# Graph attention with layer norm and eight gated feed-forward experts

A Trainium2 kernel in raw Bass, and a series of changes to it. Each change is traced through the code, then its result is given.

Nodes are handled in tiles of `NT` = 125, two tiles to a `Pair`, and `over_stages` keeps three pairs `f`, `g` and `a` at different stages of one software pipeline. After a setup phase has stored the projected rows in `table`, the Pool engine gathers `TE` = 18 columns of source rows per tile into one of four slots of `gath`, using edge windows loaded by DMA. The tensor engine turns tiles, maps per-node terms to edges, sums messages and runs the expert layers, while the scalar engine does exponentials, square roots and copies out of PSUM, and the vector engine does scans, messages and norms. Each engine has its own instruction stream, and every order between engines, and between dependent instructions of one engine, comes from explicit semaphore counts, save that matmuls complete in program order. A separate path is taken when a flag in `plan_i` is above zero.

## The inputs

The reference program's inputs, by name, type and shape:

~~~text
x: float32 [6250, 256]
src: int32 [106250]
dst: int32 [106250]
edge_attr3_1x1: float32 [106250, 1, 1]
L0_gnn_W: float32 [256, 256]
L0_gnn_w_att_src: float32 [1, 4, 64]
L0_gnn_w_att_dst: float32 [1, 4, 64]
L0_ffn_Wr: float32 [256, 8]
L0_ffn_br: float32 [8]
L0_ffn_W1: float32 [8, 256, 256]
L0_ffn_b1: float32 [8, 256]
L0_ffn_g1: float32 [8, 256]
L0_ffn_be1: float32 [8, 256]
L0_ffn_m1: float32 [8, 256]
L0_ffn_v1: float32 [8, 256]
L0_ffn_W2: float32 [8, 256, 256]
L0_ffn_b2: float32 [8, 256]
L0_ffn_g2: float32 [8, 256]
L0_ffn_be2: float32 [8, 256]
L0_ffn_m2: float32 [8, 256]
L0_ffn_v2: float32 [8, 256]
L0_ffn_Wo: float32 [8, 256, 256]
L0_ffn_bo: float32 [8, 256]
~~~

## The kernel

This version passes the check below. Parts that the changes do not touch are left out, as marked.

~~~python
from contextlib import ExitStack
import concourse.bass as bass
from concourse import mybir
ALU = mybir.AluOpType
ACT = mybir.ActivationFunctionType
AX = mybir.AxisListType
F32 = mybir.dt.float32
I32 = mybir.dt.int32
U32 = mybir.dt.uint32
F32R = mybir.dt.float32r
BF16 = mybir.dt.bfloat16
P = 128
NT = 125
D = 256
KC = D // P
H = 4
DH = D // H
ROW = D + H
ROWX = ROW + H
TE = 18
WIN = P * TE
TH = TE * H
EX = 8
SLOPE = 0.2
LN_EPS = 1e-5
BN_EPS = 1e-3
BIG = 1e37
TINY = 1e-30
RING = 2
LOW_AT = 12
NORMS = 4
SLOTS = 4
WINS = 4
SEG = 2 * H
NATIVE = 3
ROWS_CUT = ((0, 112), (112, NT))
TS = TE + 1
CHUNKS = 4
TC = TE // 2
PARTS = 3
X_GROUPS = (0, 1, 2, 4, 6, 9, 12, 15, 18, 21, 25)
X_AFTER = {0: 5, 3: 6, 6: 7, 9: 8, 12: 9}
FT = 3
class Pair:
    def __init__(self, n):
        self.n, self.half, self.par = n, n // 2, n % 2
        self.win = n % WINS
    def begins(self, d):
        return self.n < d
    def within(self, count):
        return self.n < count
    def tile(self, u):
        return self.n * 2 + u
    def slot(self, u):
        return self.tile(u) % SLOTS
    def __add__(self, d):
        return Pair(self.n + d)
def over_pairs(lo, hi, body):
    for n in range(lo, hi):
        body(Pair(n))
def over_stages(pairs, first, body):
    first(Pair(0))
    for n in range(-1, pairs):
        body(*(Pair(n + d) if 0 <= n + d < pairs else None for d in range(3)))
class Plan:
    def __init__(self, logits, sums, shift_dst, bounds, onehots, residuals, turn, runs=None, low=True):
        self.logits, self.sums, self.shift_dst, self.bounds, self.onehots = logits, sums, shift_dst, bounds, onehots
        self.residuals, self.turn, self.runs, self.low = residuals, turn, runs, low
    def messages(self, s):
        if self.low or self.runs is None:
            return self.sums.get(s + 1, ())
        first = min(self.sums) - 1
        return ((0, 1), (2, 3))[s - first] if first <= s <= first + 1 else ()
SOON = ((2, (0,)), (3, (1,)), (4, (2,)), (5, (3,)))
STEADY = Plan(0, dict(SOON), 1, 3, {3: (0,), 4: (1,), 5: (2,), 6: (3,)}, {5: (0,), 6: (1,)}, 7)
PLANS = {0: Plan(0, dict(SOON), 1, 3, {3: (0,), 4: (1,), 5: (2,), 6: (3,)}, {5: (0,), 6: (1,)}, 6, low=False),
         1: Plan(3, {5: (0,), 6: (1, 2, 3)}, 4, 5, {6: (0,), 7: (1, 2, 3)}, {7: (0, 1)}, 8, runs=2, low=False),
         2: Plan(2, {4: (0, 1), 5: (2, 3)}, 3, 4, {5: (0, 1), 6: (2, 3)}, {5: (0,), 6: (1,)}, 7, runs=1, low=False)}
def plan_of(g):
    return PLANS.get(g.n, STEADY) if g is not None else STEADY
def late(g):
    return g is not None and plan_of(g).runs is not None
def before(f, s, steps):
    return (f, s - steps) if s >= steps else (f + -1, s - steps + EX)
class Chain:
    def __init__(self, eng, sem):
        self.eng, self.sem, self.base, self.count = eng, sem, 0, 0
    def start(self, base):
        self.base, self.count = base, 0
    def did(self, ins):
        ins.then_inc(self.sem, 1)
        self.count += 1
    def settle(self, alone=None):
        self.eng.wait_ge(self.sem, self.base + self.count)
        if alone is not None:
            self.eng.sem_inc(alone, 1)
def gnn_ffn_kernel(nc, x, src, dst, dist, W, att_src, att_dst, Wr, br, W1, b1, g1, be1, m1, v1, W2, b2, g2, be2,
                   m2, v2, Wo, bo, out):
    N = x.shape[0]
    E = src.shape[0]
    TILES = N // NT
    NP = TILES // 2
    EB = E // NT
    assert NP * 2 * NT == N and EB * NT == E and TILES + 1 <= P and NP >= 4
    EPAD = (-(E + WIN)) % P
    PADDED = E + WIN + EPAD
    with ExitStack() as ctx:
        def sb(name, shape, dt=F32):
            return ctx.enter_context(nc.sbuf_tensor(name, shape, dt))
        def bank(name):
            return ctx.enter_context(nc.psum_tensor(name, [P, 512], F32))
        def sem(name):
            return ctx.enter_context(nc.semaphore(name))
        table = nc.dram_tensor("table", [N, ROW], F32, kind="Internal").ap()
        src_pad = nc.dram_tensor("src_pad", [PADDED], I32, kind="Internal").ap()
        dst_pad = nc.dram_tensor("dst_pad", [PADDED + P], I32, kind="Internal").ap()
        dist_pad = nc.dram_tensor("dist_pad", [PADDED], F32, kind="Internal").ap()
        dst_low = nc.dram_tensor("dst_low", [PADDED], BF16, kind="Internal").ap()
        ident = sb("ident", [P, P])
        iota = sb("iota", [P, NT])
        base_i = sb("base_i", [P, TILES], I32)
        base = sb("base", [P, TILES])
        node_i = sb("node_i", [P, TILES], I32)
        node = sb("node", [P, TILES])
        ids_i = sb("ids_i", [P, TILES], I32)
        bound_i = sb("bound_i", [P, 1], I32)
        bound = sb("bound", [P, 1])
        ones = sb("ones", [P, P])
        eps_ln = sb("eps_ln", [P, 1])
        pad_fill = sb("pad_fill", [P, TE], I32)
        neg_fill = sb("neg_fill", [P, TE], I32)
        ids_low = sb("ids_low", [P, TILES], BF16)
        node_low = sb("node_low", [P, TILES])
# ... lines 134 to 144 left out
        edst_parts = sb("edst_parts", [P, PARTS, TILES * H], BF16)
        plan_i = sb("plan_i", [1, P + 1], I32)
        gath = sb("gath", [P, SLOTS, TE, ROW])
        onehot = sb("onehot", [P, CHUNKS, TC, NT], F32R)
        msg_hi = sb("msg_hi", [P, TC, ROW], F32R)
        msg_lo = sb("msg_lo", [P, TC, ROW], F32R)
        onehot_t = sb("onehot_t", [P, 2, WIN], BF16)
        src_win = sb("src_win", [P, WINS, 2, TE], U32)
        dst_win = sb("dst_win", [P, WINS, 2, TE], I32)
        dist_win = sb("dist_win", [P, WINS, 2, TE])
        x_res = sb("x_res", [P, RING, 2, D])
# ... lines 156 to 178 left out
        rexp = sb("rexp", [P, 2, EX])
        rmax = sb("rmax", [P, 2])
        rsum = sb("rsum", [P, 2])
        rinv = sb("rinv", [P, 2])
        gate = sb("gate", [P, RING, 2, EX])
        gate_t = sb("gate_t", [4 * EX, 2, NT], F32R)
        gate_parts = sb("gate_parts", [P, 2, 4, EX], F32R)
        h1 = sb("h1", [P, 2, KC, 2, NT])
        h2 = sb("h2", [P, 2, KC, 2, NT])
        beat = sb("beat", [P, NT], I32)
        bankA, bankB, bankC = bank("bankA"), bank("bankB"), bank("bankC")
        wgt = bankC[:, 512 - 2 * TH:512].rearrange("p (t h) -> p t h", h=H)
        rel = bankC[:, 256:256 + RING * 2 * TE].rearrange("p (r u t) -> p r u t", r=RING, u=2)
        bankE = [bank("bankE0"), bank("bankE1")]
        bankH1, bankH2, bankY = bank("bankH1"), bank("bankH2"), bank("bankY")
        attn_in, small_in, pads_src = sem("attn_in"), sem("small_in"), sem("pads_src")
        weights_in = sem("weights_in")
        consts = sem("consts")
        dve_step = sem("dve_step")
# ... lines 198 to 206 left out
            sem("p_all"), sem("p_in"), sem("p_first"), sem("p_coarse"), sem("p_block"), sem("p_fetched"), sem("p_row"),
            sem("p_flag"), sem("p_ready"))
        setup_done = sem("setup_done")
        passed = sem("passed")
        win_in = [sem(f"win_in{i}") for i in range(WINS)]
        x_in = [sem("x_in0"), sem("x_in1")]
        dst_low_in = [sem("dst_low_in0"), sem("dst_low_in1")]
        win_first, low_first = sem("win_first"), sem("low_first")
        low_ready, low_stored = sem("low_ready"), sem("low_stored")
        rested = sem("rested")
        rows_in = [sem(f"rows_in{i}") for i in range(SLOTS)]
        esrc_kept, rel_ready = sem("esrc_kept"), sem("rel_ready")
        bounds_turned, bounds_kept = sem("bounds_turned"), sem("bounds_kept")
        runs_ready, runs_turned, carry_ready, carry_back = (
            sem("runs_ready"), sem("runs_turned"), sem("carry_ready"), sem("carry_back"))
        onehot_ready, onehotT_ready, edge_done, ed_ready, parts_ready = (
            sem("onehot_ready"), sem("onehotT_ready"), sem("edge_done"), sem("ed_ready"), sem("parts_ready"))
        logit_ready, ex_ready, msg_ready, hi_ready, lo_ready, agg_done = (
            sem("logit_ready"), sem("ex_ready"), sem("msg_ready"), sem("hi_ready"), sem("lo_ready"), sem("agg_done"))
        var_ready, std_ready, xn_ready, xT_done, xT_ready = (
# ... lines 227 to 235 left out
        table2 = nc.dram_tensor("table2", [N, ROW], F32, kind="Internal").ap()
        CH = -(-E // P)
        gp_rows = gath[:, 0, 0, :]
        gp_acc = gath[:, 0, 1, :]
        gp_res = gath[:, 0, 2, :]
        gp_dst_row = gath[:, 1, 0, 0:P].bitcast(I32)
        gp_away = gath[:, 1, 1, 0:P]
        gp_val = gath[:, 1, 2:4, :].rearrange("p a c -> p (a c)")[:, 0:H * P].rearrange("p (h e) -> p h e", h=H)
# ... lines 244 to 248 left out
        gp_src = sb("gp_src", [P, 1], U32)
        gp_dst = sb("gp_dst", [P, 1], I32)
        gp_dist = sb("gp_dist", [P, 1])
        gp_rel = sb("gp_rel", [P, 1])
# ... lines 253 to 261 left out
        MAX_STEPS, SUM_STEPS, TILE_STEPS = 3, 5, 5
        def general(eng, path):
            eng.wait_ge(p_ready, 1)
            flag = eng.value_load(plan_i[0:1, P:P + 1], min_val=0, max_val=2 * P)
            with eng.If(flag > 0):
                path()
        xnt = x1
        bn_cols = xn[:].rearrange("p u d -> p (u d)")[:, 0:2 * 5 * EX * KC].rearrange("p (l k c) -> p l k c", l=2, k=5)
        edst_rest = z[:].rearrange("p k c -> p (k c)")[:, 0:TILES * H]
        low_i = ed[:].rearrange("p s t -> p (s t)")[:, 0:2 * TILES].bitcast(I32).rearrange("p (k a) -> p k a", k=2)
        prep = onehot_t[:].rearrange("p u w -> p (u w)").bitcast(F32)
        setup = gath[:].rearrange("p r t c -> p (r t c)")
        x_first = x_res
        XALL = SLOTS * TE * ROW - (NP - 2) * 2 * D
        x_all = setup[:, XALL:SLOTS * TE * ROW]
        taken = 0
        def area(size):
            nonlocal taken
            taken += size
            assert taken <= XALL
            return setup[:, taken - size:taken]
        ft_rows = area(FT * 2 * ROW).rearrange("p (r u c) -> p r u c", r=FT, u=2)
        dst_all, dst_prev, blk = (area(EB).bitcast(I32) for _ in range(3))
        scr = area(EB)
        dst_and, dst_bf = prep[:, 0:EB].bitcast(I32), prep[:, EB:EB + EB // 2].bitcast(BF16)
        iota_i = prep[:, 1280:1280 + NT].bitcast(I32)
        wx = h2[:].rearrange("p b c u n -> p (b c u n)")[:, 0:KC * ROWX].rearrange("p (k c) -> p k c", k=KC)
        bn_rows = area(2 * P).rearrange("p (l c) -> p l c", l=2)
# ... lines 290 to 292 left out
        h1_flat = h1[:].rearrange("p b c u n -> p (b c u n)")[0:4 * EX, :]
        bo_four, bo_low, bo_i = h1_flat[:, 0:D], h1_flat[:, D:2 * D], h1_flat[:, 2 * D:2 * D + 2].bitcast(I32)
        bo_high = onehot[:, 1, :, :].rearrange("p t n -> p (t n)")[0:4 * EX, 0:D]
        J = TILES + 1
# ... lines 297 to 304 left out
        PER_WIN = 16 * 6
        PER_ROWS = 16 * TE
# ... lines 307 to 314 left out
        def load_window(eng, g):
            for u in range(2):
                first = eng.value_load(plan_i[0:1, bass.ds(g.tile(u), 1)], min_val=0, max_val=E)
                for buf, dram, off in ((src_win, src_pad.bitcast(U32), 0), (dst_win, dst_pad, 1), (dist_win, dist_pad, 0)):
                    eng.dma_start(buf[:, g.win, u, :], dram[bass.ds(first + off, WIN)].rearrange("(p t) -> p t", t=TE)
                                  ).then_inc(win_first if g.begins(1) else win_in[g.win], 16)
        def window_here(eng, g):
            if g.begins(1):
                eng.wait_ge(win_first, PER_WIN)
            else:
                eng.wait_ge(win_in[g.win], (g.n // WINS + (g.win > 0)) * PER_WIN)
        def load_low(eng, a, u):
            first = eng.value_load(plan_i[0:1, bass.ds(a.tile(u), 1)], min_val=0, max_val=E)
            eng.dma_start(onehot_t[:, u, :], dst_low[bass.ds(first, WIN)].rearrange("(a t) -> a t", a=1).broadcast_to([P, WIN])
                          ).then_inc(low_first if a.begins(1) else dst_low_in[u], 16)
        @block.sync
        def _(sp):
# ... lines 332 to 336 left out
            def store_rows(g):
                sp.wait_ge(t_kept, g.n * 2 + 2)
                for p0, p1 in ROWS_CUT:
                    sp.dma_start(table_pairs[g.n, p0:p1], ft_rows[p0:p1, g.n % FT, :, :]).then_inc(t_stored[g.n % FT], 16)
                if g.n in X_AFTER:
                    load_x(sp, X_AFTER[g.n])
# ... lines 343 to 348 left out
            def load_weights():
                for buf, dram in ((w1, W1), (w2, W2), (wo, Wo)):
                    for q in range(4):
                        sp.dma_start(buf[:, q * 4:q * 4 + 4, :], dram.rearrange("e (c k) n -> k (e c) n", k=P)[:, q * 4:q * 4 + 4, :]
                                     ).then_inc(weights_in, 16)
            def all_stored(eng):
                for r in range(FT):
                    eng.wait_ge(t_stored[r], 32 * len(range(r, NP, FT)))
# ... lines 357 to 378 left out
            def load_res(g):
                sp.dma_start(x_res[0:NT, g.par, :, :], x_pairs[g.n]).then_inc(x_in[g.par], 16)
            def load_dst_low(a, u):
                sp.wait_ge(edge_done, a.tile(u) - 1)
                load_low(sp, a, u)
            def store(f):
                sp.wait_ge(y_added, f.n * EX + EX)
                sp.dma_start(out_pairs[f.n], x1[0:NT, f.par, :, :]).then_inc(out_stored[f.par], 16)
# ... lines 387 to 390 left out
            def first(a):
                load_dst_low(a + 1, 0)
                load_dst_low(a + 1, 1)
                load_weights()
            def body(f, g, a):
                if g is not None and (g + WINS).within(NP):
                    sp.wait_ge(msg_ready, g.n * CHUNKS + 1)
                    load_window(sp, g + WINS)
                if f is not None and not f.begins(1):
                    store(f + -1)
                if a is not None and (a + 1).within(NP):
                    load_dst_low(a + 1, 0)
                if g is not None and (g + 2).within(NP):
                    sp.wait_ge(xn_ready, g.n * 2 + 2)
                    load_res(g + 2)
                if a is not None and (a + 1).within(NP):
                    load_dst_low(a + 1, 1)
# ... lines 408 to 412 left out
        def _(pool):
# ... lines 414 to 419 left out
            pool.wait_ge(consts, 3)
            pool.affine_select(out=ident[:], in_=ident[:], compare_op=ALU.is_equal, fill=0.0, base=0,
                               pattern=[[1, P]], channel_multiplier=-1).then_inc(consts, 1)
            pool.iota(iota_i[:], [[1, NT]], base=0, channel_multiplier=0).then_inc(consts, 1)
            pool.iota(base_i[:], [[NT, TILES]], base=0, channel_multiplier=0).then_inc(consts, 1)
            pool.iota(node_i[:], [[NT, TILES]], base=0, channel_multiplier=1).then_inc(consts, 1)
            pool.iota(ids_i[:], [[1, TILES]], base=0, channel_multiplier=TILES).then_inc(consts, 1)
            pool.iota(bound_i[:], [[1, 1]], base=0, channel_multiplier=NT).then_inc(consts, 1)
            pool.iota(bo_i, [[EX, 2]], base=0, channel_multiplier=1).then_inc(consts, 1)
            pool.dma_start(wr[:], Wr.rearrange("(c k) e -> k c e", k=P)).then_inc(small_in, 16)
            pool.dma_start(br_all[:], br.rearrange("(a e) -> a e", a=1).broadcast_to([P, EX])).then_inc(small_in, 16)
# ... lines 431 to 440 left out
            pool.dma_start(src_pad[E:E + WIN].rearrange("(a b) -> a b", a=P), pad_fill[:, 0:TE]).then_inc(pads_src, 16)
            pool.dma_start(dist_pad[E:E + WIN].rearrange("(a b) -> a b", a=P).bitcast(I32), pad_fill[:, 0:TE]).then_inc(pads_src, 16)
            pool.dma_start(dst_pad[1 + E:1 + E + WIN].rearrange("(a b) -> a b", a=P), neg_fill[:, 0:TE]).then_inc(pads_src, 16)
            pool.dma_start(dst_pad[0:1].rearrange("(a b) -> a b", a=1), neg_fill[0:1, 0:1]).then_inc(pads_src, 16)
# ... lines 445 to 475 left out
                    pool.nop().then_inc(tile_go, 1)
                pool.wait_ge(setup_done, 1)
            general(pool, path)
            load_window(pool, Pair(0))
            pool.wait_ge(low_stored, 48)
            for u in range(2):
                load_low(pool, Pair(0), u)
            for r in range(FT):
                pool.wait_ge(t_stored[r], 32 * len(range(r, NP, FT)))
            def rest(row):
                if row > 2 * TE:
                    pool.wait_ge(rested, row - 2 * TE)
                pool.iota(beat[:], [[1, NT]], base=0, channel_multiplier=0).then_inc(rested, 1)
            def gather(g):
                window_here(pool, g)
                for u in range(2):
                    for t in range(TE):
                        if t % TC == 0:
                            c = 2 * u + t // TC
                            if 2 <= g.n < 2 + NATIVE:
                                pool.wait_ge(agg_done, (g.n - 2) * CHUNKS + c + 1)
                            elif g.n >= 2 + NATIVE:
                                pool.wait_ge(lo_ready, (g.n - 2 - NATIVE) * CHUNKS + c + 1)
                        if not g.begins(1):
                            rest(g.tile(u) * TE + t)
                        pool.indirect_dma_start(gath[:, g.slot(u), t, :], None, table,
                                                bass.IndirectOffsetOnAxis(src_win[:, g.win, u, t:t + 1], 0)
                                                ).then_inc(rows_in[g.slot(u)], 16)
            over_pairs(0, NP, gather)
        @block.tensor
        def _(pe):
            pe.wait_ge(consts, 10)
            t_bank = (bankE, [bankB, bankY])
            def turn_x(g):
                pe.wait_ge(t_norm, g.n * 2 + 2)
                if not g.begins(1):
                    pe.wait_ge(t_xT, g.n)
# ... lines 513 to 547 left out
            def turn_bounds(f, a):
                pe.wait_ge(rel_ready, a.n + 1)
                if f is not None:
                    pe.wait_ge(gateT_kept, f.n + 1)
                for k in range(2):
                    mm = pe.transpose((bankH1 if a.begins(1) else bankA)[0:SEG, k * P:(k + 1) * P], bounds[:, k, :, :].rearrange("p u h -> p (u h)"), ident[:, :])
                mm.then_inc(bounds_turned, 1)
            def turn_runs(a):
                pe.wait_ge(runs_ready, a.n + 1)
                pe.transpose(bankC[0:SEG, 0:P], prefix[:, :, TE - 1], ident[:, :])
                pe.transpose(bankC[0:SEG, P:2 * P], suffix[:, :, 0], ident[:, :]).then_inc(runs_turned, 1)
            def turn_carry(a):
                pe.wait_ge(carry_ready, a.n + 1)
                for k in range(2):
                    mm = pe.transpose(bankC[:, k * SEG:(k + 1) * SEG], row_max[:, k * P:(k + 1) * P], ident[0:SEG, 0:SEG])
                mm.then_inc(carry_back, 1)
            def to_edges(a):
                if a.begins(1):
                    pe.wait_ge(parts_ready, 1)
                else:
                    pe.wait_ge(ed_ready, a.n)
                for u in range(2):
                    pe.wait_ge(onehotT_ready, a.tile(u) + 1)
                    for t in range(TE):
                        mm = pe.matmul(bankB[:, 0:PARTS * SEG * TE].rearrange("p (k s t) -> p k s t", k=PARTS, t=TE)[:, :, u * H:(u + 1) * H, t],
                                       onehot_t[0:NT, u, t:WIN:TE], edst_parts[0:NT, :, a.tile(u) * H:(a.tile(u) + 1) * H],
                                       start=True, stop=True)
                        if t == TE - 1:
                            mm.then_inc(edge_done, 1)
                        yield
# ... lines 578 to 595 left out
            def turn_x1(g):
                pe.wait_ge(xn_ready, g.n * 2 + 2)
                if (g + 1).within(NP):
                    pe.wait_ge(bounds_kept, g.n + 2)
                for u in range(2):
                    for c in range(KC):
                        mm = pe.transpose(bankA[:, (c * 2 + u) * NT:(c * 2 + u + 1) * NT],
                                          xn[0:NT, u, c * P:(c + 1) * P], ident[0:NT, 0:NT])
                mm.then_inc(xT_done, 1)
# ... lines 605 to 611 left out
            def turn_gate(f):
                pe.wait_ge(gate_ready, f.n + 1)
                for u in range(2):
                    mm = pe.transpose(bankA[0:4 * EX, 256 + u * NT:256 + (u + 1) * NT],
                                      gate_parts[0:NT, u, :, :].rearrange("n k e -> n (k e)").bitcast(F32), ident[0:NT, 0:NT])
                mm.then_inc(gateT_done, 1)
            def out_bias(f):
# ... lines 619 to 623 left out
                mm.then_inc(bias_done, 1)
            def layer(weights, e, operand, target, between):
                for hc in range(KC):
                    for c in range(KC):
# ... lines 628 to 630 left out
                        if hc * KC + c < KC * KC - 1:
                            between()
                return mm
            def layer1(f, e, between):
                if e or not f.begins(1):
                    pe.wait_ge(h1_kept, f.n * EX + e)
                if e == 0:
                    pe.wait_ge(xT_ready, f.n + 1)
                    if f.begins(1):
                        pe.wait_ge(weights_in, 16 * 12)
                layer(w1, e, lambda c: xT[:, f.par, c, :, :].rearrange("p u n -> p (u n)"), bankH1, between).then_inc(h1_done, 1)
            def layer2(f, e, between):
                pe.wait_ge(h1_kept, f.n * EX + e + 1)
                if e or not f.begins(1):
                    pe.wait_ge(h2_kept, f.n * EX + e)
                layer(w2, e, lambda c: h1[:, e % 2, c, :, :].rearrange("p u n -> p (u n)"), bankH2, between).then_inc(h2_done, 1)
            def layer3(f, e, between):
                pe.wait_ge(h2_kept, f.n * EX + e + 1)
                if e or not f.begins(1):
                    pe.wait_ge(y_added, f.n * EX + e)
                for u in range(2):
                    for c in range(KC):
                        mm = pe.matmul(bankY[0:NT, u * D:(u + 1) * D], h2[:, e % 2, c, u, :], wo[:, e * KC + c, :],
                                       start=(c == 0), stop=(c == KC - 1))
                        if u * KC + c < 2 * KC - 1:
                            between()
                mm.then_inc(y_done, 1)
            def nothing():
                pass
            def first(a):
                turn_bounds(None, a)
                for _ in to_edges(a):
                    pass
                ahead = to_edges(a + 1)
                for _ in range(TE):
                    next(ahead)
                turn_runs(a)
                turn_carry(a)
                for _ in ahead:
                    pass
            def body(f, g, a):
                small = to_edges(a) if f is not None and a is not None else iter(())
                plan = plan_of(g)
                def between():
                    for _ in range(2):
                        next(small, None)
                for s in range(EX + 1):
                    run = f is not None and s < EX
                    if run:
                        layer1(f, s, nothing)
                        if s == 0:
                            route(f)
                        if s == 2:
                            out_bias(f)
                    if late(g) and s == plan.logits:
                        turn_carry(g)
                    if a is not None and s == plan.bounds:
                        turn_bounds(f, a)
                    if run and (s >= 1 or not f.begins(1)):
                        layer2(*before(f, s, 1), between if 1 <= s <= 6 else nothing)
                    if run and s == 1:
                        turn_gate(f)
                    if g is not None and s == plan.turn:
                        turn_x1(g)
                    if run and (s >= 2 or not f.begins(1)):
                        layer3(*before(f, s, 2), nothing)
                    if s == 6:
                        for _ in small:
                            pass
                    if late(g) and s == plan.runs:
                        turn_runs(g)
                    if g is not None:
                        for c in plan.sums.get(s, ()):
                            aggregate(g, c)
                    if a is not None and not late(a) and s == 6:
                        turn_runs(a)
                    if a is not None and not late(a) and s == 7:
                        turn_carry(a)
# ... lines 709 to 725 left out
            last = Pair(NP - 1)
            layer2(last, EX - 1, nothing)
            layer3(last, EX - 2, nothing)
            layer3(last, EX - 1, nothing)
        @block.scalar
        def _(act):
            act.dma_start(wx[:, :, 0:D], W.rearrange("(c k) n -> k c n", k=P)).then_inc(attn_in, 16)
            act.dma_start(att[:, 0, :], att_src.rearrange("a h c -> a (h c)").broadcast_to([P, D])).then_inc(attn_in, 16)
            act.dma_start(att[:, 1, :], att_dst.rearrange("a h c -> a (h c)").broadcast_to([P, D])).then_inc(attn_in, 16)
            act.wait_ge(consts, 3)
            t_bank = (bankE, [bankB, bankY])
            def root(g):
                act.wait_ge(t_var, g.n + 1)
                act.activation(t_root[0:NT, g.n % NORMS, :], t_mv[0:NT, g.n % NORMS, :, 1], ACT.Sqrt, bias=eps_ln[0:NT, :]).then_inc(t_std, 1)
# ... lines 740 to 764 left out
            over_pairs(2, NP, turn)
            for n in (NP - 2, NP - 1):
                keep_xT(Pair(n))
                keep_rows(Pair(n - 1))
            keep_rows(Pair(NP - 1))
            def keep_esrc(a):
                if not a.begins(1):
                    act.wait_ge(logit_ready, a.n)
                for u in range(2):
                    act.wait_ge(rows_in[a.slot(u)], (a.tile(u) // SLOTS + 1) * PER_ROWS)
                    ins = act.activation(esrc[:, u * H:(u + 1) * H, 0:TE], gath[:, a.slot(u), :, D:ROW].rearrange("p t h -> p h t"), ACT.Copy)
                ins.then_inc(esrc_kept, 1)
            def keep_bounds(a):
                act.wait_ge(bounds_turned, a.n + 1)
                act.activation(bound_row[:].rearrange("r k e -> r (k e)"), (bankH1 if a.begins(1) else bankA)[0:SEG, 0:2 * P], ACT.Copy).then_inc(bounds_kept, 1)
            def keep_high(g, c):
                act.wait_ge(msg_ready, g.n * CHUNKS + c + 1)
                act.wait_ge(agg_done, g.n * CHUNKS + c)
                cols = (c % 2) * TC
                act.activation(msg_hi[:], gath[:, g.slot(c // 2), cols:cols + TC, :], ACT.Copy).then_inc(hi_ready, 1)
            def exp_logits(g):
                act.wait_ge(logit_ready, g.n + 1)
                for u in range(2):
                    ins = act.activation(gath[:, g.slot(u), :, D:ROW], lz[:, u * H:(u + 1) * H, :].rearrange("p h t -> p t h"), ACT.Exp)
                ins.then_inc(ex_ready, 1)
            def root1(g, u):
                act.wait_ge(var_ready, g.n * 2 + u + 1)
                act.activation(std[0:NT, u:u + 1], mv[0:NT, u, 1:2], ACT.Sqrt, bias=eps_ln[0:NT, :]).then_inc(std_ready, 1)
            def keep_x1T(g):
                act.wait_ge(xT_done, g.n + 1)
                act.activation(xT[:, g.par, :, :, :].rearrange("p c u n -> p (c u n)"), bankA[:, 0:2 * KC * NT], ACT.Copy).then_inc(xT_ready, 1)
            def exp_route(f):
                act.wait_ge(rsub_ready, f.n + 1)
                act.activation(rexp[0:NT, :, :], rsub[0:NT, :, :], ACT.Exp).then_inc(rexp_ready, 1)
            def keep_gate(f):
                act.wait_ge(gateT_done, f.n + 1)
                act.activation(gate_t[:].rearrange("e u n -> e (u n)"), bankA[0:4 * EX, 256:256 + 2 * NT], ACT.Copy).then_inc(gateT_kept, 1)
            def relu(f, e, l, done, target, source):
                act.wait_ge(done, f.n * EX + e + 1)
                kept = h1_kept if l == 0 else h2_kept
                for hc in range(KC):
                    ins = act.activation(target[:, e % 2, hc, :, :].rearrange("p u n -> p (u n)"),
# ... lines 807 to 810 left out
            def relu1(f, e):
                if e >= 2 or not f.begins(1):
                    act.wait_ge(h2_done, f.n * EX + e - 1)
                relu(f, e, 0, h1_done, h1, bankH1)
            def relu2(f, e):
                if e >= 2 or not f.begins(1):
                    act.wait_ge(y_done, f.n * EX + e - 1)
                relu(f, e, 1, h2_done, h2, bankH2)
            def first(a):
                keep_bounds(a)
                keep_esrc(a)
            def body(f, g, a):
                plan = plan_of(g)
                for s in range(EX + 1):
                    run = f is not None and s < EX
                    if run:
                        relu1(f, s)
                    if g is not None and not late(g) and s == plan.logits:
                        exp_logits(g)
                    if run and s == 0:
                        exp_route(f)
                    if a is not None and s == plan.bounds:
                        keep_bounds(a)
                    if a is not None and not late(a) and s == 6:
                        keep_esrc(a)
                    if g is not None and s == max(plan.residuals):
                        root1(g, 0)
                        root1(g, 1)
                    if g is not None and s == plan.turn:
                        keep_x1T(g)
                    if run and (s >= 1 or not f.begins(1)):
                        relu2(*before(f, s, 1))
                    if run and s == 1:
                        keep_gate(f)
                    if late(g) and s == plan.runs:
                        keep_esrc(g)
                    if late(g) and s == plan.logits:
                        exp_logits(g)
                    if g is not None and plan.low:
                        for c in plan.sums.get(s + 1, ()):
                            keep_high(g, c)
            def path():
                with act.Fori(0, TILES) as j:
                    with act.Fori(0, CH) as i:
                        act.wait_ge(sum_logit, j * CH + i + 1)
                        act.activation(gp_rows[:, D:ROW], gp_l, ACT.Exp).then_inc(sum_ex, 1)
# ... lines 857 to 861 left out
        def _(dve):
            own = Chain(dve, dve_step)
            dve.wait_ge(consts, 10)
            own.did(dve.tensor_copy(iota[:], iota_i[:]))
            own.did(dve.tensor_copy(base[:], base_i[:]))
            own.did(dve.tensor_copy(node[:], node_i[:]))
            own.did(dve.tensor_copy(bound[:], bound_i[:]))
# ... lines 869 to 877 left out
            def x_of(g, u):
                if g.begins(2):
                    return x_first[0:NT, g.par, u, :]
                return x_all[0:NT, bass.ds((g.n - 2) * 2 * D + u * D, D)]
            def moments(g):
                if not g.begins(1):
                    dve.wait_ge(t_var, g.n)
                dve.wait_ge(t_x[max(k for k in range(len(X_GROUPS)) if X_GROUPS[k] <= g.n)], 32)
                for u in range(2):
                    ins = dve.bn_stats(stats[0:NT, u, :], x_of(g, u))
                own.did(ins)
                own.settle()
                for u in range(2):
                    ins = dve.bn_aggr(t_mv[0:NT, g.n % NORMS, u, :], stats[0:NT, u, :])
                ins.then_inc(t_var, 1)
            def norm(g):
                dve.wait_ge(t_std, g.n + 1)
                own.did(dve.reciprocal(t_root[0:NT, g.n % NORMS, :], t_root[0:NT, g.n % NORMS, :]))
                own.settle()
                if not g.begins(2):
                    dve.wait_ge(t_turned, g.n - 1)
                for u in range(2):
                    dve.tensor_scalar(xnt[0:NT, g.par, u, :], x_of(g, u), t_mv[0:NT, g.n % NORMS, u, 0:1],
                                      t_root[0:NT, g.n % NORMS, u:u + 1], ALU.subtract, ALU.mult).then_inc(t_norm, 1)
            def normalise(g):
                moments(g)
                norm(g + -2)
            moments(Pair(0))
            moments(Pair(1))
            norm(Pair(0))
            norm(Pair(1))
            dve.wait_ge(attn_in, 48)
            for c in range(KC):
                for k in range(2):
                    own.did(dve.tensor_tensor(att_prod, wx[:, c, 0:D], att[:, k, :], ALU.mult))
                    own.settle()
                    ins = dve.tensor_reduce(wx[:, c, D + k * H:D + (k + 1) * H],
                                            att_prod.rearrange("p (h c) -> p h c", h=H), AX.X, ALU.add)
                    if c == KC - 1 and k == 1:
                        ins.then_inc(wx_ready, 1)
                    else:
                        own.did(ins)
                        own.settle()
            def aside(n):
                if n == 3:
                    dve.wait_ge(p_all, 32)
                    dve.tensor_copy(first_dst[0:NT, :], dst_all[0:NT, 0:1].broadcast_to([NT, J])).then_inc(p_first, 1)
                if n == 6:
                    dve.wait_ge(p_coarse, 1)
                    own.did(dve.tensor_scalar(scr[0:J, 0:NT], bankH1[0:J, 0:NT], bound[0:J, :], None, ALU.is_lt, ALU.add,
                                              accum_out=coarse[0:J, :]))
                    own.settle()
                    own.did(dve.tensor_scalar(blkf[0:J, :], coarse[0:J, :], -1.0, 0.0, ALU.add, ALU.max))
                    own.settle()
                    dve.tensor_copy(blk_i[0:J, :], blkf[0:J, :]).then_inc(p_block, 1)
                if n == 8:
                    own.did(dve.tensor_scalar(dst_and[0:NT, :], dst_all[0:NT, :], 255, None, ALU.bitwise_and))
                if n == 9:
                    own.settle()
                    dve.tensor_copy(dst_bf[0:NT, :], dst_and[0:NT, :]).then_inc(low_ready, 1)
                if n == 10:
                    dve.wait_ge(p_in, 32)
                    own.did(dve.tensor_tensor(scr[0:NT, :], dst_prev[0:NT, :], dst_all[0:NT, :], ALU.is_gt))
                if n == 11:
                    own.settle()
                    own.did(dve.tensor_reduce(bad1[0:NT, :], scr[0:NT, :], AX.X, ALU.max))
                if n == 12:
                    dve.wait_ge(p_fetched, 16)
                    own.did(dve.tensor_scalar(scr[0:J, :], blk[0:J, :], bound[0:J, :], None, ALU.is_lt))
                if n == 13:
                    own.settle()
                    own.did(dve.tensor_reduce(fine[0:J, :], scr[0:J, :], AX.X, ALU.add))
                    own.settle()
                    own.did(dve.scalar_tensor_tensor(startf[0:J, :], blkf[0:J, :], float(EB), fine[0:J, :], ALU.mult, ALU.add))
                    own.settle()
                    dve.nop().then_inc(p_row, 1)
                if n == 14:
                    dve.wait_ge(bn_turned, 1)
                    own.did(dve.tensor_copy(bn_cols[:].rearrange("p l k c -> p (l k c)"), bankC[:, 0:2 * 5 * EX * KC]))
# ... lines 957 to 997 left out
            def normalise_and_plan(g):
                normalise(g)
                aside(g.n)
            moments(Pair(2))
            moments(Pair(3))
            aside(3)
            over_pairs(4, NP, normalise_and_plan)
            norm(Pair(NP - 2))
            norm(Pair(NP - 1))
            def path():
                mine = Chain(dve, gp_dve)
# ... lines 1009 to 1011 left out
                with dve.Fori(0, TILES) as j:
# ... lines 1013 to 1019 left out
                    with dve.Fori(0, CH) as i:
# ... lines 1021 to 1029 left out
                        mine.settle()
                        dve.tensor_tensor(gp_nmax[0:NT], gp_nmax[0:NT], gp_cmax[0:NT], ALU.max).then_inc(max_free, 1)
                        dve.wait_ge(max_free, j * CH + i + 2)
                    mine.start(tile_base + CH * MAX_STEPS + 1)
# ... lines 1034 to 1076 left out
            def shift_dst(a):
                window_here(dve, a)
                here = rel[:, a.par, :, :]
                for u in range(2):
                    own.did(dve.tensor_scalar(here[:, u, :], dst_win[:, a.win, u, :], base[:, a.tile(u):a.tile(u) + 1], None, ALU.subtract))
# ... lines 1082 to 1097 left out
            def flat(buf):
                return buf.rearrange("p s t -> p (s t)")
            def runs(a):
                dve.wait_ge(esrc_kept, a.n + 1)
                own.settle()
                dve.tensor_tensor_scan(flat(prefix[:]), reset[:, 0:SEG * TS], flat(esrc), -BIG, ALU.add, ALU.max)
                dve.tensor_tensor_scan(flat(suffix[:])[:, ::-1], reset[:, 1:SEG * TS + 1][:, ::-1], flat(esrc)[:, ::-1], -BIG, ALU.add, ALU.max
                                       ).then_inc(runs_ready, 1)
# ... lines 1106 to 1114 left out
            def edge_sum(a):
                dve.wait_ge(edge_done, a.n * 2 + 2)
                dve.tensor_reduce(ed[:].rearrange("p s t -> p (s t)"),
                                  bankB[:, 0:PARTS * SEG * TE].rearrange("p (k c) -> p c k", k=PARTS), AX.X, ALU.add).then_inc(ed_ready, 1)
# ... lines 1119 to 1124 left out
            def make_onehot_t(g, u):
# ... lines 1126 to 1129 left out
                dve.tensor_scalar(onehot_t[0:NT, u, :], onehot_t[0:NT, u, :], node_low[0:NT, g.tile(u):g.tile(u) + 1], None,
# ... lines 1131 to 1153 left out
            def messages(g, c):
                u, cols = c // 2, (c % 2) * TC
                rows = gath[:, g.slot(u), cols:cols + TC, 0:D].rearrange("p t (h c) -> p t h c", h=H)
                dve.tensor_tensor(rows, rows, wgt[:, u * TE + cols:u * TE + cols + TC, :].unsqueeze(3).broadcast_to([P, TC, H, DH]),
                                  ALU.mult).then_inc(msg_ready, 1)
            def low_part(g, c):
                dve.wait_ge(hi_ready, (g.n - NATIVE) * CHUNKS + c + 1)
                whole = gath[:, g.slot(c // 2), (c % 2) * TC:(c % 2 + 1) * TC, :]
                dve.tensor_tensor(msg_lo[:], whole, msg_hi[:].bitcast(F32), ALU.subtract).then_inc(lo_ready, 1)
# ... lines 1163 to 1209 left out
            def add_bias(f):
                dve.wait_ge(bias_done, f.n + 1)
                for u in range(2):
                    ins = dve.tensor_tensor(x1[0:NT, f.par, u, :], bankE[u][0:NT, 0:D], x1[0:NT, f.par, u, :], ALU.add)
                ins.then_inc(bias_added, 1)
# ... lines 1215 to 1315 left out
INS = ["x", "src", "dst", "edge_attr3_1x1", "L0_gnn_W", "L0_gnn_w_att_src", "L0_gnn_w_att_dst", "L0_ffn_Wr", "L0_ffn_br",
       "L0_ffn_W1", "L0_ffn_b1", "L0_ffn_g1", "L0_ffn_be1", "L0_ffn_m1", "L0_ffn_v1", "L0_ffn_W2", "L0_ffn_b2",
       "L0_ffn_g2", "L0_ffn_be2", "L0_ffn_m2", "L0_ffn_v2", "L0_ffn_Wo", "L0_ffn_bo"]
def kernel(**inputs):
# ... lines 1320 to 1324 left out
    for name in INS:
        a = np.ascontiguousarray(inputs[name])
        arrays[f"in_{name}"] = a
        args.append(nc.dram_tensor(f"in_{name}", a.shape, mybir.dt.from_np(a.dtype), kind="ExternalInput").ap())
    out = nc.dram_tensor("out", arrays["in_x"].shape, F32, kind="ExternalOutput").ap()
# ... lines 1330 to 1332 left out
~~~

## The check

Each version is built for the chip and then run in the instruction-level simulator with its race detector on. The run must end, and the outputs must be finite and agree with the reference within bounds. A version can fail by a data race (a PSUM bank conflict among them), a semaphore race, a deadlock, NaN or inf, wrong values, a read of memory that it has not written, or a refusal by the build. The simulator fills memory that was never written with NaN and refuses most reads of bytes that still belong to an earlier tile.

## Change 1, to the kernel above

~~~diff
--- before.py
+++ after.py
@@ -840,6 +840,8 @@
                         keep_x1T(g)
                     if run and (s >= 1 or not f.begins(1)):
                         relu2(*before(f, s, 1))
+                    if f is not None and g is not None and s == max(plan.residuals):
+                        root1(g, 1)
                     if run and s == 1:
                         keep_gate(f)
                     if late(g) and s == plan.runs:
@@ -902,13 +904,8 @@
             def normalise(g):
                 moments(g)
                 norm(g + -2)
-            moments(Pair(0))
-            moments(Pair(1))
-            norm(Pair(0))
-            norm(Pair(1))
-            dve.wait_ge(attn_in, 48)
-            for c in range(KC):
-                for k in range(2):
+            def attention(k):
+                for c in range(KC):
                     own.did(dve.tensor_tensor(att_prod, wx[:, c, 0:D], att[:, k, :], ALU.mult))
                     own.settle()
                     ins = dve.tensor_reduce(wx[:, c, D + k * H:D + (k + 1) * H],
@@ -918,11 +915,18 @@
                     else:
                         own.did(ins)
                         own.settle()
+            moments(Pair(0))
+            norm(Pair(0))
+            dve.wait_ge(attn_in, 48)
+            attention(0)
+            attention(1)
+            moments(Pair(1))
+            norm(Pair(1))
             def aside(n):
                 if n == 3:
                     dve.wait_ge(p_all, 32)
                     dve.tensor_copy(first_dst[0:NT, :], dst_all[0:NT, 0:1].broadcast_to([NT, J])).then_inc(p_first, 1)
-                if n == 6:
+                if n == 7:
                     dve.wait_ge(p_coarse, 1)
                     own.did(dve.tensor_scalar(scr[0:J, 0:NT], bankH1[0:J, 0:NT], bound[0:J, :], None, ALU.is_lt, ALU.add,
                                               accum_out=coarse[0:J, :]))
@@ -930,9 +934,9 @@
                     own.did(dve.tensor_scalar(blkf[0:J, :], coarse[0:J, :], -1.0, 0.0, ALU.add, ALU.max))
                     own.settle()
                     dve.tensor_copy(blk_i[0:J, :], blkf[0:J, :]).then_inc(p_block, 1)
-                if n == 8:
+                if n == 5:
                     own.did(dve.tensor_scalar(dst_and[0:NT, :], dst_all[0:NT, :], 255, None, ALU.bitwise_and))
-                if n == 9:
+                if n == 6:
                     own.settle()
                     dve.tensor_copy(dst_bf[0:NT, :], dst_and[0:NT, :]).then_inc(low_ready, 1)
                 if n == 10:
@@ -941,10 +945,10 @@
                 if n == 11:
                     own.settle()
                     own.did(dve.tensor_reduce(bad1[0:NT, :], scr[0:NT, :], AX.X, ALU.max))
-                if n == 12:
+                if n == 13:
                     dve.wait_ge(p_fetched, 16)
                     own.did(dve.tensor_scalar(scr[0:J, :], blk[0:J, :], bound[0:J, :], None, ALU.is_lt))
-                if n == 13:
+                if n == 14:
                     own.settle()
                     own.did(dve.tensor_reduce(fine[0:J, :], scr[0:J, :], AX.X, ALU.add))
                     own.settle()
~~~

The change adds a `root1(g, 1)` call after `relu2` in the scalar `body`, computes attention columns before Pair 1's moments and norm, and renumbers several `aside` steps. Two things are to be checked: whether each `std_ready` count matches exactly one write of its `std` column per pair, and whether `scr`, `dst_bf` and `blk_i` are written and signalled in the order their readers need.

In the scalar `body` the block `if g is not None and s == max(plan.residuals):` still calls `root1(g, 0)` and `root1(g, 1)`, each one activation into `std[0:NT, u:u + 1]` with one `std_ready` increment. The added block tests the same `s`. `over_stages` first supplies both pairs with `f` = Pair 0 and `g` = Pair 1, whose residuals end at step 7. There column 1 of `std` is written, `relu2` runs for expert 6, and column 1 is written again behind the same `var_ready` count.

`relu2` waits on `y_done` and `h2_done`, whose matmuls follow `h1_kept` and `h2_kept` of earlier relus. No wait covers the first square root, so the two writes of `std` race. The pair also adds three to `std_ready` instead of two, but that surplus can mislead only later waits, so the double write is met first.

In `aside`, step 6 settles `dst_and` before `dst_bf` signals `low_ready`. Step 7 settles `scr` and `blkf` before `blk_i`, and `own.settle()` in `moments` separates later `scr` writers. That place holds.

Verdict: it fails with a data race.

Result: the version failed with a data race.

~~~text
RaceCondition: Single-core race (core 0)
WRITE(std) without proper synchronization with prior op WRITE(std) which is Activation instruction #200, but this WRITE is only synchronized with Activation instructions through #196.
Prior Instruction I-14338 : ACT Activation wait:S[var_ready]>=4 out=[dt.float32@std_set+1:[[2, 125], [1, 1]]] in=[dt.float32@mv_set+3:[[4, 125], [1, 1]], dt.float32@eps_ln_set:[[1, 125], [1, 1]], 1, 0] func=ActivationFunctionType.Sqrt  update:S[std_ready]++1
Current Instruction I-14344 : ACT Activation wait:S[var_ready]>=4 out=[dt.float32@std_set+1:[[2, 125], [1, 1]]] in=[dt.float32@mv_set+3:[[4, 125], [1, 1]], dt.float32@eps_ln_set:[[1, 125], [1, 1]], 1, 0] func=ActivationFunctionType.Sqrt  update:S[std_ready]++1
~~~

## Change 2, to the kernel above

~~~diff
--- before.py
+++ after.py
@@ -185,7 +185,6 @@
         gate_parts = sb("gate_parts", [P, 2, 4, EX], F32R)
         h1 = sb("h1", [P, 2, KC, 2, NT])
         h2 = sb("h2", [P, 2, KC, 2, NT])
-        beat = sb("beat", [P, NT], I32)
         bankA, bankB, bankC = bank("bankA"), bank("bankB"), bank("bankC")
         wgt = bankC[:, 512 - 2 * TH:512].rearrange("p (t h) -> p t h", h=H)
         rel = bankC[:, 256:256 + RING * 2 * TE].rearrange("p (r u t) -> p r u t", r=RING, u=2)
@@ -213,7 +212,6 @@
         dst_low_in = [sem("dst_low_in0"), sem("dst_low_in1")]
         win_first, low_first = sem("win_first"), sem("low_first")
         low_ready, low_stored = sem("low_ready"), sem("low_stored")
-        rested = sem("rested")
         rows_in = [sem(f"rows_in{i}") for i in range(SLOTS)]
         esrc_kept, rel_ready = sem("esrc_kept"), sem("rel_ready")
         bounds_turned, bounds_kept = sem("bounds_turned"), sem("bounds_kept")
@@ -482,10 +480,10 @@
                 load_low(pool, Pair(0), u)
             for r in range(FT):
                 pool.wait_ge(t_stored[r], 32 * len(range(r, NP, FT)))
-            def rest(row):
-                if row > 2 * TE:
-                    pool.wait_ge(rested, row - 2 * TE)
-                pool.iota(beat[:], [[1, NT]], base=0, channel_multiplier=0).then_inc(rested, 1)
+            def landed(g, u, t):
+                if t < 2:
+                    g, u, t = (g, u - 1, t + TE) if u else (g + -1, 1, t + TE)
+                pool.wait_ge(rows_in[g.slot(u)], (g.tile(u) // SLOTS * TE + t - 1) * 16)
             def gather(g):
                 window_here(pool, g)
                 for u in range(2):
@@ -497,7 +495,7 @@
                             elif g.n >= 2 + NATIVE:
                                 pool.wait_ge(lo_ready, (g.n - 2 - NATIVE) * CHUNKS + c + 1)
                         if not g.begins(1):
-                            rest(g.tile(u) * TE + t)
+                            landed(g, u, t)
                         pool.indirect_dma_start(gath[:, g.slot(u), t, :], None, table,
                                                 bass.IndirectOffsetOnAxis(src_win[:, g.win, u, t:t + 1], 0)
                                                 ).then_inc(rows_in[g.slot(u)], 16)
~~~

The change removes `beat`, `rest` and the `rested` semaphore, and paces each gather after the first pair by waiting in `landed` on `rows_in`. Two things are to be checked: whether the slot and count computed for `t < 2` name the row two back, and whether each intermediate `rows_in` value awaited is unambiguous while another gather may be counting on that semaphore.

For `t >= 2`, `landed` asks the tile's own slot for `t - 1` gathers beyond those of earlier tiles there, which counts rows up to `t - 2`. For `t < 2` it steps to the preceding tile and adds 18 to `t`. At Pair 1, `u` = 0, `t` = 0 this gives tile 1, slot 1 and (0 + 18 - 1) * 16 = 272, which is row 16 of tile 1, two back. The slot and count are the intended ones.

Pair 0 skips `landed`, so all 18 gathers of tile 1 are issued with no wait between them on `rows_in[1]`, for 288 in total. "DMA: Bandwidth & Descriptors" in the Trainium skill says sixteen engines each post one increment and finish independently. Row 17's increments can stand in for row 16's, so 272 may be reached with row 16 still missing. The count has several meanings, which is a semaphore race. No printed reader of `gath` relies on it, since `keep_esrc` awaits the full 288; by the printed lines a chip would lose only pacing, but the check refuses such a wait.

Verdict: it fails with a semaphore race.

Result: the version failed with a semaphore race.

~~~text
SemaphoreRace: Pool (I-2151) waits for semaphore $157 rows_in1 >= 272, which can be met by Pool (I-2096) (incremented it to 16), Pool (I-2099) (incremented it to 32), Pool (I-2102) (incremented it to 48), Pool (I-2105) (incremented it to 64), Pool (I-2108) (incremented it to 80), Pool (I-2111) (incremented it to 96), Pool (I-2114) (incremented it to 112), Pool (I-2117) (incremented it to 128), Pool (I-2120) (incremented it to 144), Pool (I-2123) (incremented it to 160), Pool (I-2126) (incremented it to 176), Pool (I-2129) (incremented it to 192), Pool (I-2132) (incremented it to 208), Pool (I-2135) (incremented it to 224), Pool (I-2138) (incremented it to 240), Pool (I-2141) (incremented it to 256), Pool (I-2144) (incremented it to 272) and also by Pool (I-2099) (incremented it to 32), Pool (I-2102) (incremented it to 48), Pool (I-2105) (incremented it to 64), Pool (I-2108) (incremented it to 80), Pool (I-2111) (incremented it to 96), Pool (I-2114) (incremented it to 112), Pool (I-2117) (incremented it to 128), Pool (I-2120) (incremented it to 144), Pool (I-2123) (incremented it to 160), Pool (I-2126) (incremented it to 176), Pool (I-2129) (incremented it to 192), Pool (I-2132) (incremented it to 208), Pool (I-2135) (incremented it to 224), Pool (I-2138) (incremented it to 240),  [cut]
~~~

## Change 3, to the kernel above

~~~diff
--- before.py
+++ after.py
@@ -213,7 +213,6 @@
         dst_low_in = [sem("dst_low_in0"), sem("dst_low_in1")]
         win_first, low_first = sem("win_first"), sem("low_first")
         low_ready, low_stored = sem("low_ready"), sem("low_stored")
-        rested = sem("rested")
         rows_in = [sem(f"rows_in{i}") for i in range(SLOTS)]
         esrc_kept, rel_ready = sem("esrc_kept"), sem("rel_ready")
         bounds_turned, bounds_kept = sem("bounds_turned"), sem("bounds_kept")
@@ -482,10 +481,8 @@
                 load_low(pool, Pair(0), u)
             for r in range(FT):
                 pool.wait_ge(t_stored[r], 32 * len(range(r, NP, FT)))
-            def rest(row):
-                if row > 2 * TE:
-                    pool.wait_ge(rested, row - 2 * TE)
-                pool.iota(beat[:], [[1, NT]], base=0, channel_multiplier=0).then_inc(rested, 1)
+            def rest():
+                pool.iota(beat[:], [[1, NT]], base=0, channel_multiplier=0)
             def gather(g):
                 window_here(pool, g)
                 for u in range(2):
@@ -497,7 +494,7 @@
                             elif g.n >= 2 + NATIVE:
                                 pool.wait_ge(lo_ready, (g.n - 2 - NATIVE) * CHUNKS + c + 1)
                         if not g.begins(1):
-                            rest(g.tile(u) * TE + t)
+                            rest()
                         pool.indirect_dma_start(gath[:, g.slot(u), t, :], None, table,
                                                 bass.IndirectOffsetOnAxis(src_win[:, g.win, u, t:t + 1], 0)
                                                 ).then_inc(rows_in[g.slot(u)], 16)
~~~

The change removes the `rested` semaphore, so the `iota` into `beat` before each later gather neither waits nor signals. Two things are to be checked: whether successive writes of `beat` on the Pool engine are ordered without a semaphore, and whether the gathers into `gath` keep every ordering they need from `agg_done`, `lo_ready` and `rows_in` alone.

`rest()` is now one `pool.iota(beat[:], ...)` over all 128 partitions, with no wait in front and no increment behind. It is first called at Pair 1, `u` = 0, `t` = 0, after `window_here`. A gather follows, then `rest()` for `t` = 1. `TC` is 9, so `t % TC == 0` is false there and no wait stands between the two writes of the same bytes. "GPSIMD Engine Reference" in the Trainium skill states that an instruction's completion does not hold back the next Pool instruction. Nothing orders the second write of `beat` after the first, so the detector meets a data race. A chip would not be harmed by these two writes: each core writes its own 16 partitions in turn, every write carries the same numbers, and no printed line reads `beat`.

The gathers do not touch `beat`. A slot returns after four tiles, two pairs, and from Pair 2 each chunk start awaits the `agg_done` or `lo_ready` count of the pair that held the slot. `keep_esrc` awaits full multiples of `PER_ROWS` = 288. That place holds.

Verdict: it fails with a data race.

Result: the version failed with a data race.

~~~text
RaceCondition: Single-core race (core 0)
WRITE(beat) without proper synchronization with prior op WRITE(beat) which is Pool instruction #89, but this WRITE is only synchronized with Pool instructions through #18.
Prior Instruction I-2149 :  PL Iota wait:S[win_in1]>=96 out=[dt.int32@beat_set:[[125, 128], [1, 125]]] pattern=[[1, 125]] base=0 channel_multiplier=0 
Current Instruction I-2153 :  PL Iota out=[dt.int32@beat_set:[[125, 128], [1, 125]]] pattern=[[1, 125]] base=0 channel_multiplier=0 
~~~
